# A change to a kernel

A Trainium2 kernel in raw Bass. Each change is traced through the code before it is run; then its result is given, and at the end why.

## The inputs

From the reference program:

~~~python
kernel_name = 'mk_decoder_postln_d1_seqx_r8_44c269'
~~~

The reference program's inputs, by name, type and shape:

~~~text
x: float32 [32, 64, 256]
ctx_512: float32 [32, 64, 64]
L0_attn_Wq: float32 [192, 256]
L0_attn_Wk: float32 [192, 256]
L0_attn_Wv: float32 [384, 256]
L0_attn_Wa: float32 [6, 256]
L0_attn_Wb: float32 [6, 256]
L0_attn_A_log: float32 [6]
L0_attn_dt_bias: float32 [6]
L0_attn_conv_q_w: float32 [192, 1, 4]
L0_attn_conv_k_w: float32 [192, 1, 4]
L0_attn_conv_v_w: float32 [384, 1, 4]
L0_attn_Wg: float32 [384, 256]
L0_attn_norm_w: float32 [64]
L0_attn_Wo: float32 [256, 384]
L0_xattn_q_norm_w: float32 [256]
L0_xattn_k_norm_w: float32 [64]
L0_xattn_w_out: float32 [256, 256]
L0_ffn_wa: float32 [256, 16]
L0_ffn_rg: float32 [16, 256, 128]
L0_ffn_rgb: float32 [16, 128]
L0_ffn_rw1: float32 [16, 256, 128]
L0_ffn_rb1: float32 [16, 128]
L0_ffn_rw2: float32 [16, 128, 256]
L0_ffn_rb2: float32 [16, 256]
L0_ffn_sg: float32 [2, 256, 128]
L0_ffn_sgb: float32 [2, 128]
L0_ffn_sw1: float32 [2, 256, 128]
L0_ffn_sb1: float32 [2, 128]
L0_ffn_sw2: float32 [2, 128, 256]
L0_ffn_sb2: float32 [2, 256]
~~~

## The kernel

This version passes the check below. Parts that the changes do not touch are left out, as marked.

~~~python
from contextlib import ExitStack
import numpy as np
import concourse.bass as bass
from concourse import mybir
F32 = mybir.dt.float32
BF16 = mybir.dt.bfloat16
U32 = mybir.dt.uint32
ALU = mybir.AluOpType
ACT = mybir.ActivationFunctionType
AXX = mybir.AxisListType.X
B, T, D = 32, 64, 256
NTOK = B * T
P = 128
NT = NTOK // P
KD = D // P
H, DK, DV = 6, 32, 64
HH = H // 2
KR = HH * DK
HV = H * DV
KSZ = 4
GT = 512
NG = NTOK // GT
SPG = GT // P
SEQG = GT // T
NCH = 7
ROWS = [KR] * 4 + [P] * 3
# ... lines 27 to 31 left out
E, SH, F = 16, 2, 128
NE = E + SH
NSLOT = 48
EW = 2 * KD * F + D
# ... lines 36 to 38 left out
C_ID = 0
# ... lines 40 to 52 left out
C_PRE = C_TILE + NSLOT
C_ONE = C_PRE + P
NCONST = C_ONE + P
def constants():
# ... lines 57 to 78 left out
    c[:, C_TILE:C_TILE + NSLOT] = np.arange(NSLOT)[None, :]
# ... lines 80 to 92 left out
def at(count):
    return count + HEAD
def alone(eng):
    eng.nop(nofuse=True)
# ... lines 97 to 101 left out
def build(nc, xt_d, x_d, ctx_d, consts_d, row_d, col_d, wc_d, wg_d, wo_d, wout_d, wa_d, wexp_d, bias_d, out_d):
    with ExitStack() as ctx:
# ... lines 104 to 106 left out
        def counted(engine, name):
            s = ctx.enter_context(nc.semaphore(name))
            engine_sems[engine].append(s)
            return s
# ... lines 111 to 117 left out
        bias_dr = nc.dram_tensor("bias_dr", [3, E * 2 * F + NE * D], BF16, kind="Internal").ap()
        slots_dr = nc.dram_tensor("slots_dr", [(NSLOT + 4) * P, D], F32, kind="Internal").ap()
        expert_dr = nc.dram_tensor("expert_dr", [NSLOT * P, D], F32, kind="Internal").ap()
        inverse_dr = nc.dram_tensor("inverse_dr", [B, 2, BL, 2, HH * BL], F32, kind="Internal").ap()
        BPC = (E * 2 * F + NE * D) // P
# ... lines 123 to 126 left out
        onesb = sb("onesb", P, BF16)
        negb = sb("negb", 2 * T, BF16)
        xT = sb("xT", KD * NTOK)
        xn = sb("xn", NT * D)
        arena = sb("arena", 4 * NTOK)
# ... lines 132 to 141 left out
        brow = sb("brow", E * 2 * F, BF16)
# ... lines 143 to 149 left out
        ident = consts[:, C_ID:C_ID + P]
        tmask = consts[:, C_TM:C_TM + T]
        ps = ctx.enter_context(nc.psum_tensor("ps", [P, 8, 512], F32))
        x3 = xn[:].rearrange("p (n d) -> p n d", d=D)
# ... lines 154 to 168 left out
        s_xt = [dma_sem(f"xt_in{g}") for g in range(NG)]
# ... lines 170 to 194 left out
        xs = work[:, 0:KD * GT].rearrange("p (k n) -> p k n", k=KD)
        ybuf = work[:, 1024:1024 + 4 * GT].rearrange("p (j n) -> p j n", j=4)
        vs = work[:, 3072:3072 + 3 * GT].rearrange("p (j n) -> p j n", j=3)
        sqs = work[:, 4608:4608 + 4 * GT].rearrange("p (j n) -> p j n", j=4)
        ssb = work[:, 6656:6656 + GT]
# ... lines 200 to 219 left out
        rb = arena[:, 0:HH * BL * BL].rearrange("p (h i t) -> p h i t", h=HH, i=BL)
        nb_flat = arena[:, HH * BL * BL:2 * HH * BL * BL]
# ... lines 222 to 226 left out
        def invert(eng, sem, h0, nh, tmp):
# ... lines 228 to 232 left out
            for k, t in enumerate(range(BL - 1, 0, -1)):
# ... lines 234 to 239 left out
                eng.tensor_tensor(nb[:, h0:h0 + nh, 0:t, t:BL], nb[:, h0:h0 + nh, 0:t, t:BL], prod,
                                  ALU.subtract).then_inc(sem, 1)
# ... lines 242 to 245 left out
        wsol = arena[:, 6144:6912].rearrange("p (u c) -> p u c", u=2)
        ysb = arena[:, 6912:7680].rearrange("p (u c) -> p u c", u=2)
# ... lines 248 to 284 left out
        kblk = arena[:, 0:4096].rearrange("p (u f h n) -> p u f h n", u=2, f=2, h=8)
        prob = arena[:, 4096:6144].rearrange("p (u f h k) -> p u f h k", u=2, f=2, h=8)
        probT = arena[:, 6144:8192].rearrange("p (u f c) -> p u f c", u=2, f=2)
# ... lines 288 to 300 left out
        sd2 = stats[:, 2 * NT:3 * NT]
# ... lines 302 to 323 left out
        s_sub = counted("dve", "shifted_scores_ready")
        s_exp = counted("act", "exponentials_ready")
        s_sum = counted("dve", "row_sums_step")
        s_pr = counted("dve", "probabilities_ready")
        s_pt = counted("pe", "probabilities_turned")
        s_pte = counted("act", "probabilities_turned_in_sbuf")
        s_pv = counted("pe", "softmax_outputs_ready")
        s_ove = counted("act", "softmax_outputs_in_sbuf")
        s_xp = counted("pe", "softmax_projected")
        s_xr2 = counted("dve", "second_residual_added")
# ... lines 334 to 340 stand in the diff
        s_ln2a = counted("act", "second_layernorm_deviation_ready")
        s_ln2d = counted("dve", "second_layernorm_scale_ready")
        x2T3 = xT3
        wres = vsg
# ... lines 345 to 352 stand in the diff
            return arena[:, 3072 + k * NT * E:3072 + (k + 1) * NT * E].rearrange("p (n e) -> p n e", e=E)
        elog, aff, lower, pick, pick2, spare, chosen, cum, cum2, slot = (route(k) for k in range(10))
        elog_flat = arena[:, 3072:3072 + NT * E]
        best = arena[:, 5632:5632 + 8 * NT].rearrange("p (k n) -> p k n", k=8)
        w_flat = arena[:, 5632 + 5 * NT:5632 + 7 * NT]
        byexp = arena[:, 5760:5760 + 8 * E].rearrange("p (k e) -> p k e", k=8)
        by_tile = arena[:, 6468:6468 + NSLOT * E].rearrange("p (j e) -> p j e", e=E)
        expert_f = arena[:, 7236:7236 + NSLOT]
        bn3 = arena[:, 7284:7332].rearrange("p (b t c) -> p b t c", b=2, t=4)
        mv3 = arena[:, 7332:7348].rearrange("p (b t c) -> p b t c", b=2, t=4)
        sd3 = arena[:, 7348:7356].rearrange("p (b t) -> p b t", b=2)
        ri3 = arena[:, 7356:7364].rearrange("p (b t) -> p b t", b=2)
        ob = arena[:, 0:2 * 4 * D].rearrange("p (b c) -> p b c", b=2)
        slots_i = sb("slots_i", 2 * NT, U32)
        idxs = sb("idxs", 2 * 8, U32)
        expert_i = sb("expert_i", NSLOT, U32)
        W4 = 4
        xg = work[:, 0:W4 * D].rearrange("p (v c) -> p v c", v=W4)
        xgT = work[:, 1024:1024 + W4 * D].rearrange("p (v k n) -> p v k n", v=W4, k=KD)
        geb = work[:, 2048:2048 + W4 * F].rearrange("p (v c) -> p v c", v=W4)
        yhb = work[:, 2560:2560 + W4 * F].rearrange("p (v c) -> p v c", v=W4)
        yTb = work[:, 3072:3072 + W4 * F].rearrange("p (v c) -> p v c", v=W4)
        yob = work[:, 3584:3584 + W4 * D].rearrange("p (v c) -> p v c", v=W4)
# ... lines 376 to 381 left out
        s_xg = [dma_sem(f"slot_rows_in{v}") for v in range(W4)]
        s_yout = [dma_sem(f"slot_rows_out{v}") for v in range(W4)]
# ... lines 384 to 390 left out
        s_xgt = counted("pe", "slot_rows_turned")
        s_xge = counted("act", "slot_rows_turned_in_sbuf")
        s_hh = counted("pe", "slot_hidden_ready")
        s_gg = counted("act", "slot_gate_ready")
        s_yh = counted("dve", "slot_product_ready")
        s_yt = counted("pe", "slot_product_turned")
        s_yte = counted("dve", "slot_product_turned_in_sbuf")
        s_yo = counted("pe", "slot_output_ready")
        s_yoe = counted("act", "slot_output_in_sbuf")
        s_f1 = counted("dve", "expert_rows_added")
        s_rw = dma_sem("router_weights_in")
# ... lines 402 to 408 stand in the diff
        s_ge = counted("act", "gate_branch_ready")
        s_yy = counted("dve", "hidden_product_ready")
        s_eot = counted("pe", "expert_output_tile_ready")
        s_ac = counted("dve", "expert_output_added")
        s_bn3 = counted("dve", "last_layernorm_stats_step")
        s_sd3 = counted("act", "last_layernorm_deviation_ready")
        s_ri3 = counted("dve", "last_layernorm_scale_ready")
        s_ob = counted("dve", "output_rows_ready")
        PIN = 4
        block = ctx.enter_context(nc.Block())
        @block.sync
        def _(sp):
            for v in range(W4):
                sp.sem_inc(s_yout[v], 16)
# ... lines 423 to 428 left out
            sp.dma_start(xT3[:, :, 0:GT], xt_d.rearrange("(k p) n -> p k n", k=KD)[:, :, 0:GT]).then_inc(s_xt[0], 16)
            sp.dma_start(wg3, wg_d.rearrange("(k p) c -> p k c", k=KD)).then_inc(s_wg, 16)
            sp.dma_start(wc3, wc_d.rearrange("(k p) c -> p k c", k=KD)).then_inc(s_wg, 16)
            for g in range(1, NG):
                sp.dma_start(xT3[:, :, g * GT:(g + 1) * GT],
                             xt_d.rearrange("(k p) n -> p k n", k=KD)[:, :, g * GT:(g + 1) * GT]).then_inc(s_xt[g], 16)
# ... lines 435 to 441 left out
            for j in range(NSLOT + 2):
                sp.dma_start(slots_dr[j * P:(j + 1) * P], zero[:]).then_inc(s_zero_in, 16)
# ... lines 444 to 446 left out
            sp.dma_start(brow[0:3, :], bias_dr[:, 0:E * 2 * F]).then_inc(s_brow, 16)
            with sp.Fori(0, NT // 2) as i:
# ... lines 449 to 472 left out
            with sp.Fori(0, NT // 4) as k:
# ... lines 474 to 484 left out
            with sp.Fori(0, NT // 2) as i:
# ... lines 486 to 491 left out
                                     ctx_d.rearrange("(n s k) c -> n k s c", s=2, k=T)[bass.ds(n, 1)]
                                     .rearrange("n k s c -> (n k) s c")).then_inc(s_vin[u], 16)
            sp.wait_ge(s_og, at(NT))
            sp.wait_ge(s_rsd, at(NT))
            for e in range(0, E, 4):
                sp.dma_start(wres[:, e * EW:(e + 4) * EW].rearrange("p (e c) -> p e c", e=4),
                             wexp_d[e:e + 4].rearrange("e p c -> p e c")).then_inc(s_wr, 16)
            sp.dma_start(wsh, wexp_d[E:NE].rearrange("e p c -> p e c")).then_inc(s_rw, 16)
            sp.dma_start(wab[:].rearrange("p (k e) -> p k e", k=KD),
                         wa_d.rearrange("(k p) e -> p k e", k=KD)).then_inc(s_rw, 16)
# ... lines 502 to 518 stand in the diff
                    sp.wait_ge(s_ob, at(m + 1))
                    sp.dma_start(out_d[bass.ds(m * 4 * P, 4 * P)].rearrange("(t p) d -> p t d", p=P),
                                 ob[:, b, :].rearrange("p (t d) -> p t d", t=4)).then_inc(s_out[b], 16)
# ... lines 522 to 528 stand in the diff
            pe.wait_ge(s_cst, 48)
            pe.wait_ge(s_wg, 32)
            for g in range(NG):
                pe.wait_ge(s_xt[g], 16)
            with pe.Fori(0, NG) as g:
                pe.wait_ge(s_xs, at(g + 1))
                alone(pe)
                for m in range(SPG):
                    pe.wait_ge(s_gev, at(SPG * g + m - 1))
                    alone(pe)
                    for k in range(KD):
# ... lines 540 to 542 left out
                def turn_values(j):
# ... lines 544 to 551 left out
                    for m in range(SPG):
                        mm = pe.transpose(ps[:, 6, m * P:(m + 1) * P], vs[:, j, m * P:(m + 1) * P], ident)
                    mm.then_inc(s_vtr, 1)
                for j in range(NCH):
                    pe.wait_ge(s_conv, at(bank_free(j, g)))
                    alone(pe)
                    for k in range(KD):
                        mm = pe.matmul(ps[0:ROWS[j], BANK[j], :], wc3[:, k, CH0[j]:CH0[j] + ROWS[j]],
                                       xT3[:, k, bass.ds(g * GT, GT)], start=(k == 0), stop=(k == KD - 1))
# ... lines 561 to 574 left out
                for m in range(SPG):
                    mm = pe.transpose(ps[:, 6, m * P:(m + 1) * P], ssb[:, m * P:(m + 1) * P], ident)
                mm.then_inc(s_sst, 1)
            pe.wait_ge(s_n2, at(NG))
            pe.wait_ge(s_gev, at(NT))
            pe.wait_ge(s_conv, at(NCH * NG))
            pe.wait_ge(s_idb, at(3))
            alone(pe)
            with pe.Fori(0, NT // 2) as i:
# ... lines 584 to 661 left out
            def turn_heads(i):
                for u in range(2):
# ... lines 664 to 666 left out
                    for k in range(3):
                        mm = pe.transpose(ps[:, 6 + u, k * P:(k + 1) * P], og[:, u, k * P:(k + 1) * P], ident)
# ... lines 669 to 688 left out
            with pe.Fori(0, NT // 4 - 1) as k:
# ... lines 690 to 697 left out
            def turn_keys_queries(i):
                for u in range(2):
# ... lines 700 to 702 left out
                    pe.wait_ge(s_xr2, at(n - 5))
                    alone(pe)
                    for w, src in enumerate((kx, qr)):
                        for f in range(2):
                            c = 2 * P * w + P * f
                            mm = pe.transpose(ps[:, u, c:c + P], src[:, u, f * P:(f + 1) * P], ident)
# ... lines 709 to 725 left out
            def turn_probabilities(i):
                for u in range(2):
                    n = 2 * i + u
                    for f in range(2):
# ... lines 730 to 732 left out
                        for c in range(4):
                            mm = pe.transpose(ps[:, 6 + f, c * P:(c + 1) * P],
                                              prob[:, u, f, 2 * c:2 * c + 2, :].rearrange("p h k -> p (h k)"), ident)
                        mm.then_inc(s_pt, 1)
            def attend_softmax(i, last=False):
                for u in range(2):
                    n = 2 * i + u
                    pe.wait_ge(s_vb, at(n + 1))
                    if not last:
# ... lines 742 to 763 left out
            with pe.Fori(0, NT // 2 - 2) as i:
                score(i + 1)
                turn_keys_queries(i + 2)
                turn_probabilities(i)
                attend_softmax(i)
                project_softmax(i)
            score(NT // 2 - 1)
            turn_probabilities(NT // 2 - 2)
            attend_softmax(NT // 2 - 2, last=True)
            project_softmax(NT // 2 - 2)
            turn_probabilities(NT // 2 - 1)
# ... lines 775 to 799 stand in the diff
                        pe.wait_ge(s_yy, at(SH * (g - 1) + e + 1))
                    for w in range(2):
                        for c in range(KD):
                            o = w * KD * F + c * F
                            mm = pe.matmul(ps[:, 2 * w + e, :], wsh[:, e, o:o + F], x2T3[:, c, g * GT:(g + 1) * GT],
                                           start=(c == 0), stop=(c == KD - 1))
                    mm.then_inc(s_h, 1)
            def shared_outputs(g):
                pe.wait_ge(s_yy, at(SH * (g + 1)))
                for t in range(SPG):
                    if g > 0:
                        pe.wait_ge(s_ac, at(SPG * (g - 1) + t + 1))
                    o = ps[:, 4 + t, 0:D]
                    for e in range(SH):
                        pe.matmul(o, onesb[0:3, :], brow2[0:3, (E + e) * D:(E + e + 1) * D], start=(e == 0), stop=False)
                    for e in range(SH):
# ... lines 816 to 824 stand in the diff
            pe.matmul(ps[:, 7, 0:NT * E], consts[:, C_ONE:C_ONE + P], chosen.rearrange("p n e -> p (n e)"),
                      start=True, stop=True).then_inc(s_pre, 1)
            shared_hidden(1)
            pe.wait_ge(s_slots, at(1))
            for g in range(NG):
                shared_outputs(g)
                if g + 2 < NG:
                    shared_hidden(g + 2)
            pe.wait_ge(s_ac, at(NT))
            pe.wait_ge(s_yy, at(SH * NG))
# ... lines 835 to 856 stand in the diff
                    for k in range(KD):
# ... lines 858 to 876 stand in the diff
            act.wait_ge(s_cst, 48)
            with act.Fori(0, NG) as g:
                def first_tap(j):
                    act.wait_ge(s_proj, at(NCH * g + j + 1))
                    act.wait_ge(s_silu, at(bank_free(j, g)))
                    act.activation(ybuf[0:ROWS[j], BANK[j], :], ps[0:ROWS[j], BANK[j], :], ACT.Copy,
                                   scale=taps[0:ROWS[j], j, KSZ - 1:KSZ]).then_inc(s_tap0, 1)
                def silu(j):
                    act.wait_ge(s_conv, at(NCH * g + j + 1))
                    if j < 4:
                        dst = arena[0:KR, bass.ds(g * GT + j * NTOK, GT)]
# ... lines 888 to 891 left out
                for m in range(SPG):
                    n = SPG * g + m
                    act.wait_ge(s_gmm, at(n + 1))
                    act.activation(sg[:, bass.ds(n * HV, HV)], ps[:, 4 + m % 2, 0:HV], ACT.Silu)
                    act.activation(ab[:, bass.ds(n * 2 * H, 2 * H)], ps[:, 4 + m % 2, HV:NGATE],
                                   ACT.Copy).then_inc(s_gev, 1)
# ... lines 898 to 904 left out
                act.activation(ssb, ps[:, 7, :], ACT.Copy).then_inc(s_ssev, 1)
                for j in range(3):
                    act.wait_ge(s_vtr, at(3 * g + j + 1))
                    act.activation(
                        vt[:, bass.ds(SPG * HV * g, SPG * HV)].rearrange("p (m c) -> p m c", m=SPG)[:, :, j * P:(j + 1) * P],
                        ps[:, 6, :].rearrange("p (m c) -> p m c", m=SPG), ACT.Copy).then_inc(s_vev, 1)
            a_t, b_t = tab(T_A), tab(T_B)
            act.wait_ge(s_gd, at(2))
            act.activation(a_t, a_t, ACT.Exp, scale=-1.0).then_inc(s_gk, 1)
            act.activation(b_t, ab3[:, :, H:2 * H], ACT.Exp, scale=-1.0).then_inc(s_gk, 1)
            act.activation(rowp[:, R_ALOG:R_ALOG + H], rowp[:, R_ALOG:R_ALOG + H], ACT.Exp).then_inc(s_gk, 1)
# ... lines 916 to 920 left out
            act.activation(tab(T_RQ).rearrange("p (n h) -> p n h", h=H), n23[:, :, 0:H],
                           ACT.Sqrt, scale=float(DK)).then_inc(s_gk, 1)
            with act.Fori(0, NT // 2) as i:
                for u in range(2):
                    n = 2 * i + u
                    act.wait_ge(s_kmm, at(n - 1))
                    for f in range(2):
                        ins = act.activation(kst[0:KR, u, f, :], arena[0:KR, bass.ds(n * P + (2 + f) * NTOK, P)], ACT.Copy)
# ... lines 929 to 931 left out
                    act.activation(est[:, u].rearrange("p h t -> p (h t)"), ps[:, u, 0:H * T], ACT.Exp).then_inc(s_e, 1)
            act.wait_ge(s_zero, at(2))
            act.wait_ge(s_kd, at(2))
            act.activation(rk, rk, ACT.Sqrt, bias=eps, scale=1.0 / CKV).then_inc(s_ka, 1)
            act.wait_ge(s_zero, at(3))
            def keep_solves(i):
                for u in range(2):
# ... lines 939 to 941 left out
                    act.activation(wsol[:, u, :], ps[:, u, 0:HV], ACT.Copy).then_inc(s_w, 1)
            def keep_coupling(i):
                for u in range(2):
# ... lines 945 to 947 left out
                    act.activation(ysb[:, u, :], ps[:, 2 + u, 0:HV], ACT.Copy).then_inc(s_y, 1)
            def head_roots(i):
                for u in range(2):
                    n = 2 * i + u
                    act.wait_ge(s_ms, at(n + 1))
                    act.activation(ms[:, u, :], ms[:, u, :], ACT.Sqrt, bias=eps, scale=1.0 / DV).then_inc(s_rms, 1)
            def keep_heads(i):
                for u in range(2):
# ... lines 956 to 958 left out
                    act.activation(ogT[:, u].rearrange("p k n -> p (k n)"), ps[:, 6 + u, 0:3 * P], ACT.Copy).then_inc(s_ote, 1)
# ... lines 960 to 967 left out
            with act.Fori(0, NT // 2 - 1) as i:
# ... lines 969 to 977 left out
            act.activation(rq_tab, rq_tab, ACT.Sqrt, bias=eps16, scale=float(HD)).then_inc(s_rqa, 1)
            def keep_keys_queries(i):
                for u in range(2):
# ... lines 981 to 984 left out
                    act.activation(kqT[:, u].rearrange("p w f n -> p (w f n)"), ps[:, u, :], ACT.Copy).then_inc(s_kqe, 1)
            def exponentials(i):
                for u in range(2):
                    n = 2 * i + u
                    for f in range(2):
                        act.wait_ge(s_sub, at(2 * n + f + 1))
                        alone(act)
                        act.activation(prob[:, u, f], prob[:, u, f], ACT.Exp,
                                       scale=rq_tab[:, bass.ds(n, 1)]).then_inc(s_exp, 1)
            def keep_probabilities(i):
                for u in range(2):
                    n = 2 * i + u
                    for f in range(2):
                        act.wait_ge(s_pt, at(2 * n + f + 1))
                        act.wait_ge(s_pv, at(n - 1))
                        act.activation(probT[:, u, f, :], ps[:, 6 + f, :], ACT.Copy).then_inc(s_pte, 1)
            def keep_attended(i):
                for u in range(2):
# ... lines 1003 to 1005 left out
                    act.activation(oT[:, u].rearrange("p f n -> p (f n)"), ps[:, u, 0:D], ACT.Copy).then_inc(s_ove, 1)
            def spread_keys(i):
                for u in range(2):
# ... lines 1009 to 1011 left out
                    act.activation(kx[:, u, :].rearrange("p (g r c) -> p g r c", g=NKV, r=4),
                                   over(krope[:, bass.ds(n * CKV, CKV)].rearrange("p (g c) -> p g c", g=NKV), 2, 4),
                                   ACT.Copy).then_inc(s_kx, 1)
# ... lines 1015 to 1019 left out
            keep_keys_queries(1)
            with act.Fori(0, NT // 2 - 2) as i:
                spread_keys(i + 2)
                keep_keys_queries(i + 2)
                keep_probabilities(i)
                exponentials(i + 1)
                keep_attended(i)
            keep_probabilities(NT // 2 - 2)
            exponentials(NT // 2 - 1)
            keep_attended(NT // 2 - 2)
            keep_probabilities(NT // 2 - 1)
# ... lines 1031 to 1054 stand in the diff
                if 1 <= g < NG - 1:
                    stage_rows(g + 1)
                for e in range(SH):
                    m = SH * g + e
                    act.wait_ge(s_h, at(m + 1))
                    if g > 0:
# ... lines 1061 to 1082 stand in the diff
                    act.wait_ge(s_bn3, at(8 * (m + 1)))
                    act.wait_ge(s_ri3, at(m - 1))
                    act.activation(sd3[:, b, :], mv3[:, b, :, 1], ACT.Sqrt, bias=eps).then_inc(s_sd3, 1)
        @block.vector
        def _(dve):
            start_counts(dve, "dve")
            dve.wait_ge(s_cst, 48)
            dve.memset(zero[:], 0.0).then_inc(s_bs, 1)
            dve.memset(onesb[:], 1.0).then_inc(s_idb, 1)
            dve.tensor_copy(idb[:], ident).then_inc(s_idb, 1)
            dve.tensor_copy(negb[:], consts[:, C_NEG:C_NEG + 2 * T]).then_inc(s_idb, 1)
            dve.wait_ge(s_brow, 16)
            for k in range(3):
                if k > 0:
                    dve.wait_ge(s_bs, at(2 * k))
                    dve.tensor_tensor(bsp[:, k * BPC:(k + 1) * BPC], bsp[:, (k - 1) * BPC:k * BPC],
                                      bsb[:, (k - 1) * BPC:k * BPC], ALU.subtract).then_inc(s_bs, 1)
                    dve.wait_ge(s_bs, at(2 * k + 1))
                dve.tensor_copy(bsb[:, k * BPC:(k + 1) * BPC], bsp[:, k * BPC:(k + 1) * BPC]).then_inc(s_bs, 1)
            with dve.Fori(0, NG) as g:
# ... lines 1103 to 1115 left out
                for f in range(2):
                    ins = dve.tensor_copy(
                        n2[:, bass.ds(SPG * 2 * H * g, SPG * 2 * H)].rearrange(
                            "p (m q f h) -> p m q f h", m=SPG, q=2, f=2)[:, :, :, f, :],
                        ps[:, 6, :].rearrange("p (m q f c) -> p m q f c", m=SPG, q=2, f=2)[:, :, :, f, 0:HH])
# ... lines 1121 to 1130 left out
            dve.wait_ge(s_n2, at(NG))
# ... lines 1132 to 1145 left out
            with dve.Fori(0, NT // 2) as i:
                for u in range(2):
                    n = 2 * i + u
                    dve.wait_ge(s_kmm, at(n - 1))
                    for f in range(2):
                        ins = dve.tensor_tensor(blk[0:KR, u, f, 1], over(arena[0:KR, bass.ds(n * P + f * NTOK, P)], 1, HH),
# ... lines 1152 to 1180 left out
            def finish_solution(i):
                for u in range(2):
                    n = 2 * i + u
                    dve.wait_ge(s_z, at(n + 1))
                    dve.tensor_tensor(wsol[:, u, :], wsol[:, u, :], ps[:, 4 + u, 0:HV], ALU.subtract).then_inc(s_w2, 1)
# ... lines 1186 to 1205 left out
            def add_residual(i):
                for u in range(2):
# ... lines 1208 to 1210 left out
                    dve.tensor_tensor(xr[:, u, :], ps[:, u, 0:D], xn[:, bass.ds(n * D, D)], ALU.add).then_inc(s_xr, 1)
# ... lines 1212 to 1220 left out
            def norm_rows(i):
                for u in range(2):
# ... lines 1223 to 1226 left out
                    dve.tensor_scalar(xn[:, bass.ds(n * D, D)], xr[:, u, :], mv[:, u, 0:1], rsd[:, u, :],
                                      ALU.subtract, ALU.mult).then_inc(s_x1, 1)
# ... lines 1229 to 1234 left out
            with dve.Fori(0, NT // 2 - 1) as i:
# ... lines 1236 to 1247 left out
            def shift_scores(i):
                for u in range(2):
                    n = 2 * i + u
                    for f in range(2):
# ... lines 1252 to 1256 left out
                        dve.tensor_tensor(prob[:, u, f], sc, over(mxs[:, u, f], 2, T), ALU.subtract).then_inc(s_sub, 1)
# ... lines 1258 to 1269 left out
            def add_softmax(i):
                for u in range(2):
# ... lines 1272 to 1274 left out
                    row = xn[:, bass.ds(n * D, D)]
                    dve.tensor_tensor(row, ps[:, u, D:2 * D], row, ALU.add).then_inc(s_xr2, 1)
                    dve.wait_ge(s_xr2, at(n + 1))
                    alone(dve)
                    dve.bn_stats(bn2[:, u, :], row).then_inc(s_bn2, 1)
# ... lines 1280 to 1282 left out
                    dve.wait_ge(s_bn2, at(2 * n + 2))
                    alone(dve)
                    dve.tensor_copy(mv2_flat[:, bass.ds(2 * n, 2)], mv2s[:, u, :]).then_inc(s_mv2, 1)
            shift_scores(0)
            with dve.Fori(0, NT // 2 - 1) as i:
                normalise(i)
                shift_scores(i + 1)
                add_softmax(i)
            normalise(NT // 2 - 1)
            add_softmax(NT // 2 - 1)
# ... lines 1293 to 1316 stand in the diff
            for k, sel in enumerate((pick, pick2)):
                routed(dve.tensor_reduce(best[:, k], left, AXX, ALU.max))
                routed(dve.tensor_tensor(lower, left, over(best[:, k], 2, E), ALU.is_lt))
                routed(dve.scalar_tensor_tensor(lower, lower, 64.0, iota, ALU.mult, ALU.add))
                routed(dve.tensor_reduce(best[:, 2], lower, AXX, ALU.min))
                routed(dve.tensor_tensor(sel, iota, over(best[:, 2], 2, E), ALU.is_equal))
                if k == 0:
                    routed(dve.scalar_tensor_tensor(spare, sel, -4.0, left, ALU.mult, ALU.add))
                    left = spare
            dve.tensor_tensor(chosen, pick, pick2, ALU.add).then_inc(s_mask, 1)
            def shared_products(g):
                for e in range(SH):
                    m = SH * g + e
                    dve.wait_ge(s_ge, at(m + 1))
                    if g > 0:
                        dve.wait_ge(s_eot, at(SPG * g))
                    dve.scalar_tensor_tensor(ybf[:, e, :], ps[:, 2 + e, :], colp[:, E + e + W_B1:E + e + W_B1 + 1],
                                             hbuf[:, e, :], ALU.add, ALU.mult).then_inc(s_yy, 1)
            def shared_sums(g):
                dve.wait_ge(s_xst, at(g + 1))
                for t in range(SPG):
                    n = SPG * g + t
                    dve.wait_ge(s_eot, at(n + 1))
                    row = xn[:, n * D:(n + 1) * D]
                    dve.scalar_tensor_tensor(row, row, 2.0, ps[:, 4 + t, 0:D], ALU.mult, ALU.add).then_inc(s_ac, 1)
            shared_products(0)
            dve.wait_ge(s_pre, at(1))
            routed(dve.tensor_copy(slot, ps[:, 6, 0:NT * E].rearrange("p (n e) -> p n e", e=E)))
            routed(dve.tensor_copy(cum, ps[:, 7, 0:NT * E].rearrange("p (n e) -> p n e", e=E)))
            routed(dve.tensor_tensor(slot, slot, cum, ALU.subtract))
# ... lines 1347 to 1355 left out
            routed(dve.tensor_tensor(spare, over(upto[:, NT - 1], 2, NT), over(consts[:, C_K128:C_K128 + NT], 1, E), ALU.is_gt))
            routed(dve.tensor_reduce(byexp[:, 0], spare, AXX, ALU.add))
            routed(dve.tensor_copy(byexp[:, 1], byexp[:, 0]))
            last = running_sum(byexp[:, 1], byexp[:, 2], E)
            routed(dve.tensor_tensor(byexp[:, 3], last, byexp[:, 0], ALU.subtract))
            routed(dve.tensor_scalar(byexp[:, 3], byexp[:, 3], float(P), None, ALU.mult))
            routed(dve.tensor_tensor(slot, slot, over(byexp[:, 3], 1, NT), ALU.add))
            for k, sel in enumerate((pick, pick2)):
                routed(dve.tensor_tensor(lower, sel, slot, ALU.mult))
                routed(dve.tensor_reduce(best[:, 3 + k], lower, AXX, ALU.add))
                routed(dve.tensor_copy(slots_i[:].rearrange("p (n k) -> p n k", k=2)[:, :, k], best[:, 3 + k]))
            routed(dve.tensor_tensor(by_tile, over(last, 1, NSLOT), over(consts[:, C_TILE:C_TILE + NSLOT], 2, E), ALU.is_le))
            routed(dve.tensor_reduce(expert_f, by_tile, AXX, ALU.add))
            routed(dve.tensor_scalar(expert_f, expert_f, float(E - 1), None, ALU.min))
            dve.tensor_copy(expert_i[:], expert_f).then_inc(s_slots, 1)
            routed(dve.tensor_tensor(best[:, 3], best[:, 0], best[:, 1], ALU.add))
# ... lines 1372 to 1393 stand in the diff
                for t in range(4):
                    n = 4 * m + t
                    row = xn[:, bass.ds(n * D, D)]
                    for k in range(2):
                        if k > 0:
                            dve.wait_ge(s_f1, at(2 * n + 1))
                        dve.scalar_tensor_tensor(row, got[:, b, 2 * t + k, :], w_flat[:, bass.ds(n + k * NT, 1)], row,
                                                 ALU.mult, ALU.add).then_inc(s_f1, 1)
                for t in range(4):
                    n = 4 * m + t
                    dve.wait_ge(s_f1, at(2 * n + 2))
                    alone(dve)
                    dve.bn_stats(bn3[:, b, t], xn[:, bass.ds(n * D, D)]).then_inc(s_bn3, 1)
# ... lines 1407 to 1411 left out
            def norm_last(i, b):
# ... lines 1413 to 1417 left out
                for t in range(4):
                    n = 4 * m + t
                    ins = dve.tensor_scalar(ob[:, b, t * D:(t + 1) * D], xn[:, bass.ds(n * D, D)], mv3[:, b, t, 0:1],
                                            ri3[:, b, t:t + 1], ALU.subtract, ALU.mult)
                ins.then_inc(s_ob, 1)
            with dve.Fori(0, NT // 8) as i:
# ... lines 1424 to 1428 left out
        def _(pool):
            start_counts(pool, "pool")
            pool.wait_ge(s_cst, 48)
            for g in range(NG):
# ... lines 1433 to 1436 left out
            for b in range(2):
                pool.dma_start(slots_dr[(NSLOT + 2 + b) * P:(NSLOT + 3 + b) * P], zero[:]).then_inc(s_scat[b], 16)
            with pool.Fori(0, NG) as g:
                pool.wait_ge(s_gmm, at(SPG * g))
                pool.tensor_copy(xs, xT3[:, :, bass.ds(g * GT, GT)]).then_inc(s_xs, 1)
                for j in range(4):
                    pool.wait_ge(s_silu, at(NCH * g + j + 1))
                    pool.wait_ge(s_ss, at(g))
                    src = arena[0:KR, bass.ds(g * GT + j * NTOK, GT)]
                    pool.tensor_tensor(sqs[0:KR, j, :], src, src, ALU.mult).then_inc(s_sq, 1)
            pool.wait_ge(s_gd, at(9))
            pool.wait_ge(s_ss, at(NG))
            with pool.Fori(0, NT // 2) as i:
                for u in range(2):
# ... lines 1451 to 1455 left out
                    for f in range(2):
                        ins = pool.tensor_tensor(blk[0:KR, u, f, 0],
                                                 over(arena[0:KR, bass.ds(n * P + (2 + f) * NTOK, P)], 1, HH),
# ... lines 1459 to 1510 left out
            with pool.Fori(0, NT // 2 - 1) as i:
# ... lines 1512 to 1518 left out
            def rotate_queries(i):
                for u in range(2):
# ... lines 1521 to 1523 left out
                    row = xn[:, bass.ds(n * D, D)]
                    pool.tensor_tensor(qt1[:, u, :], row, rope_q[0], ALU.mult)
                    for z in range(2):
                        ins = pool.tensor_tensor(qt2[:, u, :].rearrange(halves, h=NH, z=2)[:, :, z],
                                                 row.rearrange(halves, h=NH, z=2)[:, :, 1 - z],
# ... lines 1529 to 1554 left out
            with pool.Fori(0, NT // 2 - 1) as i:
# ... lines 1556 to 1560 left out
            pool.wait_ge(s_zero_in, 16 * (NSLOT + 2))
            with pool.Fori(0, NT // 8) as i:
                for b in range(2):
# ... lines 1564 to 1568 left out
                    for c in range(8):
                        pool.indirect_dma_start(
                            out=slots_dr, out_offset=bass.IndirectOffsetOnAxis(ap=idxs[:, 8 * b + c:8 * b + c + 1], axis=0),
                            in_=xst[:, b, c // 2 * D:(c // 2 + 1) * D], in_offset=None).then_inc(s_scat[b], 16)
            for v in range(W4):
                pool.wait_ge(s_yout[v], 16 * (NSLOT // W4) + 16)
            pool.wait_ge(s_yo, at(NSLOT))
            with pool.Fori(0, NT // 8) as i:
# ... lines 1577 to 1587 left out
def kernel(**inputs):
# ... lines 1589 to 1592 left out
    x = _np.ascontiguousarray(a["x"]).reshape(NTOK, D)
# ... lines 1594 to 1602 left out
    row = cat([a["L0_attn_A_log"], a["L0_attn_dt_bias"], a["L0_xattn_q_norm_w"], a["L0_xattn_k_norm_w"]])
# ... lines 1604 to 1606 left out
    lay = lambda w: w.reshape(-1, KD, P, F).transpose(0, 2, 1, 3).reshape(-1, P, KD * F)
    pair = lambda u, w: cat([u.reshape(-1, KD, P, F), w.reshape(-1, KD, P, F)], axis=3).transpose(0, 2, 1, 3).reshape(-1, P, 2 * KD * F)
    arrays = {
        "xt": x.T, "x": x, "ctx": a["ctx_512"].reshape(NTOK, CKV), "consts": constants(),
        "row": row.reshape(NROW), "col": col,
        "wc": cat([wq, wk, wv]).T, "wg": cat([a["L0_attn_Wg"], a["L0_attn_Wa"], a["L0_attn_Wb"]]).T,
        "wo": a["L0_attn_Wo"].T, "wout": a["L0_xattn_w_out"].T, "wa": a["L0_ffn_wa"],
        "wexp": cat([cat([pair(g[0:E], w1[0:E]), w2[0:E]], axis=2), cat([lay(g[E:NE]), lay(w1[E:NE]), w2[E:NE]], axis=2)]),
        "bias": cat([cat([a["L0_ffn_rgb"], a["L0_ffn_rb1"]], axis=1).reshape(-1), a["L0_ffn_rb2"].reshape(-1),
                     a["L0_ffn_sb2"].reshape(-1)]).reshape(P, (E * 2 * F + NE * D) // P),
# ... lines 1617 to 1619 left out
    for name in arrays:
        arrays[name] = _np.ascontiguousarray(arrays[name], dtype=_np.float32)
        args.append(nc.dram_tensor(name + "_dram", arrays[name].shape, F32, kind="ExternalInput").ap())
    out = nc.dram_tensor("out_dram", (NTOK, D), F32, kind="ExternalOutput").ap()
# ... lines 1624 to 1626 left out
~~~

## The check

Each version is built for the chip and then run in the instruction-level simulator with its race detector on. The run must end, and the outputs must be finite and agree with the reference within bounds. A version can fail by a data race, a semaphore race, a deadlock, NaN or inf, wrong values, a read of memory that it has not written, or a refusal by the build. The simulator fills memory that was never written with NaN and refuses most reads of bytes that still belong to an earlier tile.

## Change 1, to the kernel above

~~~diff
--- before.py
+++ after.py
@@ -334,7 +334,6 @@
         mv2s = work[:, 4460:4464].rearrange("p (u c) -> p u c", u=2)
         mv2_flat = stats[:, 0:2 * NT]
         s_mv2 = counted("dve", "second_layernorm_stats_kept")
-        s_x2c = counted("dve", "second_layernorm_rows_kept")
         s_bn2 = counted("dve", "second_layernorm_stats_step")
         s_rqa = counted("act", "query_scale_act_step")
         s_rqd = counted("dve", "query_scale_ready")
@@ -345,8 +344,7 @@
         wsh = work[:, 7768:7768 + SH * EW].rearrange("p (u c) -> p u c", u=SH)
         hbuf = arena[:, 0:2 * GT].rearrange("p (u c) -> p u c", u=2)
         ybf = arena[:, 1024:1024 + 2 * GT].rearrange("p (u c) -> p u c", u=2)
-        x2s = arena[:, 2048:2048 + 2 * D].rearrange("p (u c) -> p u c", u=2)
-        x2Ts = arena[:, 2560:2560 + 2 * D].rearrange("p (u k n) -> p u k n", u=2, k=KD)
+        logitT = arena[0:E, 0:NTOK]
         wab = sb("wab", KD * E)
         brow2 = work[:, 4608:4608 + NE * D // 2].bitcast(BF16)
         def route(k):
@@ -402,7 +400,9 @@
         s_x2 = counted("dve", "second_layernorm_done")
         s_x2t = counted("pe", "tokens_turned")
         s_x2e = counted("act", "tokens_turned_in_sbuf")
-        s_lg = counted("pe", "router_logits_ready")
+        s_lg = counted("pe", "router_logits_by_expert_ready")
+        s_lt = counted("act", "router_logits_by_expert_in_sbuf")
+        s_lgt = counted("pe", "router_logits_turned")
         s_el = counted("act", "router_exponentials_ready")
         s_rt = counted("dve", "routing_step")
         s_h = counted("pe", "hidden_ready")
@@ -502,17 +502,22 @@
             sp.dma_start(brow2[0:3, :], bias_dr[:, E * 2 * F:]).then_inc(s_rw, 16)
             for b in range(2):
                 sp.wait_ge(s_scat[b], 16 + 16 * NT)
-            for v in range(W4):
-                sp.dma_start(xg[:, v, :], slots_dr[v * P:(v + 1) * P]).then_inc(s_xg[v], 16)
-            with sp.Fori(0, NSLOT // W4) as i:
+            def load_rows(i):
                 for v in range(W4):
-                    j = W4 * i + v
-                    sp.wait_ge(s_xgt, at(j + 1))
-                    sp.dma_start(xg[:, v, :], slots_dr[bass.ds((j + W4) * P, P)]).then_inc(s_xg[v], 16)
+                    sp.wait_ge(s_xgt, at(W4 * (i - 1) + v + 1))
+                    sp.dma_start(xg[:, v, :], slots_dr[bass.ds((W4 * i + v) * P, P)]).then_inc(s_xg[v], 16)
+            def store_rows(i):
                 for v in range(W4):
                     j = W4 * i + v
                     sp.wait_ge(s_yoe, at(j + 1))
                     sp.dma_start(expert_dr[bass.ds(j * P, P)], yob[:, v, :]).then_inc(s_yout[v], 16)
+            load_rows(0)
+            load_rows(1)
+            with sp.Fori(0, NSLOT // W4 - 2) as i:
+                load_rows(i + 2)
+                store_rows(i)
+            store_rows(NSLOT // W4 - 2)
+            store_rows(NSLOT // W4 - 1)
             with sp.Fori(0, NT // 8) as i:
                 for b in range(2):
                     m = 2 * i + b
@@ -522,7 +527,7 @@
             for b in range(2):
                 sp.wait_ge(s_out[b], 16 * (NT // 8) + 16)
             for v in range(W4):
-                sp.wait_ge(s_xg[v], 16 * (NSLOT // W4 + 1))
+                sp.wait_ge(s_yout[v], 16 * (NSLOT // W4) + 16)
         @block.tensor
         def _(pe):
             start_counts(pe, "pe")
@@ -775,25 +780,30 @@
             attend_softmax(NT // 2 - 1, last=True)
             project_softmax(NT // 2 - 1)
             pe.wait_ge(s_rw, 48)
-            with pe.Fori(0, NT // 2) as i:
-                for u in range(2):
-                    n = 2 * i + u
-                    pe.wait_ge(s_x2, at(n + 1))
-                    pe.wait_ge(s_xr2, at(NT))
-                    pe.wait_ge(s_x2e, at(n - 1))
-                    alone(pe)
+            for g in range(NG + 2):
+                if g < NG:
+                    for t in range(SPG):
+                        n = SPG * g + t
+                        pe.wait_ge(s_x2, at(n + 1))
+                        if g > 0:
+                            pe.wait_ge(s_x2e, at(n - SPG + 1))
+                        for k in range(KD):
+                            mm = pe.transpose(ps[:, t, k * P:(k + 1) * P], xn[:, n * D + k * P:n * D + (k + 1) * P], ident)
+                        mm.then_inc(s_x2t, 1)
+                if 1 <= g <= NG:
+                    pe.wait_ge(s_x2e, at(SPG * g))
+                    if g > 2:
+                        pe.wait_ge(s_lt, at(g - 2))
                     for k in range(KD):
-                        mm = pe.transpose(ps[:, u, k * P:(k + 1) * P], x2s[:, u, k * P:(k + 1) * P], ident)
-                    mm.then_inc(s_x2t, 1)
-                for u in range(2):
-                    n = 2 * i + u
-                    pe.wait_ge(s_x2e, at(n + 1))
-                    pe.wait_ge(s_el, at(n - 1))
-                    alone(pe)
-                    for k in range(KD):
-                        mm = pe.matmul(ps[:, 2 + u, 0:E], x2Ts[:, u, k, :], wab[:, k * E:(k + 1) * E],
+                        mm = pe.matmul(ps[0:E, 4 + g % 2, :], wab[:, k * E:(k + 1) * E], x2T3[:, k, (g - 1) * GT:g * GT],
                                        start=(k == 0), stop=(k == KD - 1))
                     mm.then_inc(s_lg, 1)
+                if g >= 2:
+                    pe.wait_ge(s_lt, at(g - 1))
+                    for t in range(SPG):
+                        n = SPG * (g - 2) + t
+                        mm = pe.transpose(ps[:, 6, n * E:(n + 1) * E], logitT[:, n * P:(n + 1) * P], ident[0:E, 0:E])
+                    mm.then_inc(s_lgt, 1)
             def shared_hidden(g):
                 for e in range(SH):
                     if g > 0:
@@ -816,9 +826,8 @@
                         mm = pe.matmul(o, ybf[:, e, t * P:(t + 1) * P], wsh[:, e, 2 * KD * F:EW],
                                        start=False, stop=(e == SH - 1))
                     mm.then_inc(s_eot, 1)
-            pe.wait_ge(s_el, at(NT))
-            pe.wait_ge(s_x2e, at(NT))
             shared_hidden(0)
+            pe.wait_ge(s_el, at(1))
             pe.wait_ge(s_mask, at(1))
             pe.matmul(ps[:, 6, 0:NT * E], consts[:, C_PRE:C_PRE + P], chosen.rearrange("p n e -> p (n e)"),
                       start=True, stop=True)
@@ -835,22 +844,18 @@
             pe.wait_ge(s_wr, 64)
             pe.wait_ge(s_brow, 48)
             pe.wait_ge(s_slots, at(1))
-            with pe.Fori(0, NSLOT // W4) as i:
+            def turn_rows(i):
                 for v in range(W4):
-                    j = W4 * i + v
                     pe.wait_ge(s_xg[v], 16 * (i + 1))
-                    pe.wait_ge(s_yte, at(j - W4 + 1))
                     alone(pe)
                     for k in range(KD):
                         mm = pe.transpose(ps[:, 2 * v, k * P:(k + 1) * P], xg[:, v, k * P:(k + 1) * P], ident)
                     mm.then_inc(s_xgt, 1)
-                which = []
+            def hidden(i):
                 for v in range(W4):
                     j = W4 * i + v
                     e = pe.value_load(expert_i[0:1, bass.ds(j, 1)], min_val=0, max_val=E - 1)
-                    which.append(e)
                     pe.wait_ge(s_xge, at(j + 1))
-                    pe.wait_ge(s_yoe, at(j - W4 + 1))
                     alone(pe)
                     h = ps[:, 2 * v + 1, 0:2 * F]
                     pe.matmul(h, onesb[0:3, :], brow[0:3, bass.ds(e * (2 * F), 2 * F)], start=True, stop=False)
@@ -858,19 +863,33 @@
                         mm = pe.matmul(h, xgT[:, v, k, :],
                                        wres[:, bass.ds(e * EW + k * 2 * F, 2 * F)], start=False, stop=(k == KD - 1))
                     mm.then_inc(s_hh, 1)
+            def turn_products(i):
                 for v in range(W4):
                     j = W4 * i + v
                     pe.wait_ge(s_yh, at(j + 1))
+                    pe.wait_ge(s_yte, at(j - W4 + 1))
                     alone(pe)
                     pe.transpose(ps[:, 2 * v, 2 * P:3 * P], yhb[:, v, :], ident).then_inc(s_yt, 1)
+            def outputs(i):
                 for v in range(W4):
                     j = W4 * i + v
+                    e = pe.value_load(expert_i[0:1, bass.ds(j, 1)], min_val=0, max_val=E - 1)
                     pe.wait_ge(s_yte, at(j + 1))
+                    pe.wait_ge(s_yoe, at(j - W4 + 1))
                     alone(pe)
                     o = ps[:, 2 * v + 1, D:2 * D]
-                    pe.matmul(o, onesb[0:3, :], brow2[0:3, bass.ds(which[v] * D, D)], start=True, stop=False)
-                    pe.matmul(o, yTb[:, v, :], wres[:, bass.ds(which[v] * EW + 2 * KD * F, D)],
+                    pe.matmul(o, onesb[0:3, :], brow2[0:3, bass.ds(e * D, D)], start=True, stop=False)
+                    pe.matmul(o, yTb[:, v, :], wres[:, bass.ds(e * EW + 2 * KD * F, D)],
                               start=False, stop=True).then_inc(s_yo, 1)
+            turn_rows(0)
+            hidden(0)
+            with pe.Fori(0, NSLOT // W4 - 1) as i:
+                turn_rows(i + 1)
+                turn_products(i)
+                outputs(i)
+                hidden(i + 1)
+            turn_products(NSLOT // W4 - 1)
+            outputs(NSLOT // W4 - 1)
         @block.scalar
         def _(act):
             start_counts(act, "act")
@@ -1031,24 +1050,23 @@
             keep_attended(NT // 2 - 1)
             act.wait_ge(s_mv2, at(NT))
             act.activation(sd2, mv2[:, :, 1], ACT.Sqrt, bias=eps).then_inc(s_ln2a, 1)
-            with act.Fori(0, NT // 2) as i:
-                for u in range(2):
-                    n = 2 * i + u
-                    act.wait_ge(s_x2t, at(n + 1))
-                    act.wait_ge(s_lg, at(n - 1))
-                    src = ps[:, u, 0:D].rearrange("p (k n) -> p k n", k=KD)
-                    act.activation(x2Ts[:, u], src, ACT.Copy)
-                    act.activation(x2T3[:, :, bass.ds(n * P, P)], src, ACT.Copy).then_inc(s_x2e, 1)
-                for u in range(2):
-                    n = 2 * i + u
-                    act.wait_ge(s_lg, at(n + 1))
-                    alone(act)
-                    act.activation(elog_flat[:, bass.ds(n * E, E)], ps[:, 2 + u, 0:E], ACT.Exp, scale=-1.0).then_inc(s_el, 1)
+            for g in range(NG + 1):
+                if g < NG:
+                    for t in range(SPG):
+                        n = SPG * g + t
+                        act.wait_ge(s_x2t, at(n + 1))
+                        act.activation(x2T3[:, :, n * P:(n + 1) * P], ps[:, t, 0:D].rearrange("p (k n) -> p k n", k=KD),
+                                       ACT.Copy).then_inc(s_x2e, 1)
+                if g > 0:
+                    act.wait_ge(s_lg, at(g))
+                    act.activation(logitT[:, (g - 1) * GT:g * GT], ps[0:E, 4 + g % 2, :], ACT.Copy).then_inc(s_lt, 1)
+            act.wait_ge(s_lgt, at(NG))
+            act.activation(elog_flat, ps[:, 6, 0:NT * E], ACT.Exp, scale=-1.0).then_inc(s_el, 1)
             def stage_rows(m):
                 if m >= 2:
                     act.wait_ge(s_scat[m % 2], 128 * (m // 2) + 16)
                 act.activation(xst[:, m % 2, :], xn[:, m * 4 * D:(m + 1) * 4 * D], ACT.Copy).then_inc(s_xst, 1)
-            act.wait_ge(s_x2c, at(NT))
+            act.wait_ge(s_x2, at(NT))
             stage_rows(0)
             stage_rows(1)
             for g in range(NG):
@@ -1061,22 +1079,31 @@
                         act.wait_ge(s_yy, at(m - 1))
                     act.activation(hbuf[:, e, :], ps[:, e, :], ACT.Gelu,
                                    bias=colp[:, E + e + W_GB:E + e + W_GB + 1]).then_inc(s_ge, 1)
-            with act.Fori(0, NSLOT // W4) as i:
+            def keep_rows(i):
                 for v in range(W4):
                     j = W4 * i + v
                     act.wait_ge(s_xgt, at(j + 1))
                     act.wait_ge(s_hh, at(j - W4 + 1))
                     act.activation(xgT[:, v].rearrange("p k n -> p (k n)"), ps[:, 2 * v, 0:D], ACT.Copy).then_inc(s_xge, 1)
+            def gates(i):
                 for v in range(W4):
                     j = W4 * i + v
                     act.wait_ge(s_hh, at(j + 1))
                     act.wait_ge(s_yh, at(j - W4 + 1))
                     act.activation(geb[:, v, :], ps[:, 2 * v + 1, 0:F], ACT.Gelu).then_inc(s_gg, 1)
+            def keep_outputs(i):
                 for v in range(W4):
                     j = W4 * i + v
                     act.wait_ge(s_yo, at(j + 1))
                     act.wait_ge(s_yout[v], 16 * i + 16)
                     act.activation(yob[:, v, :], ps[:, 2 * v + 1, D:2 * D], ACT.Copy).then_inc(s_yoe, 1)
+            keep_rows(0)
+            gates(0)
+            with act.Fori(0, NSLOT // W4 - 1) as i:
+                keep_rows(i + 1)
+                keep_outputs(i)
+                gates(i + 1)
+            keep_outputs(NSLOT // W4 - 1)
             with act.Fori(0, NT // 8) as i:
                 for b in range(2):
                     m = 2 * i + b
@@ -1293,24 +1320,17 @@
             dve.wait_ge(s_ln2a, at(1))
             dve.reciprocal(sd2, sd2).then_inc(s_ln2d, 1)
             dve.wait_ge(s_ln2d, at(1))
-            with dve.Fori(0, NT // 2) as i:
-                for u in range(2):
-                    n = 2 * i + u
-                    row = xn[:, bass.ds(n * D, D)]
-                    dve.wait_ge(s_x2t, at(n - 1))
-                    dve.wait_ge(s_x2c, at(n - 1))
-                    dve.tensor_scalar(x2s[:, u, :], row, mv2_flat[:, bass.ds(2 * n, 1)], sd2[:, bass.ds(n, 1)],
-                                      ALU.subtract, ALU.mult).then_inc(s_x2, 1)
-                    dve.wait_ge(s_x2, at(n + 1))
-                    alone(dve)
-                    dve.tensor_copy(row, x2s[:, u, :]).then_inc(s_x2c, 1)
+            for n in range(NT):
+                row = xn[:, n * D:(n + 1) * D]
+                dve.tensor_scalar(row, row, mv2_flat[:, 2 * n:2 * n + 1], sd2[:, n:n + 1],
+                                  ALU.subtract, ALU.mult).then_inc(s_x2, 1)
             steps = [0]
             def routed(ins):
                 ins.then_inc(s_rt, 1)
                 steps[0] += 1
                 dve.wait_ge(s_rt, at(steps[0]))
             iota = over(consts[:, C_IOTA:C_IOTA + E], 1, NT)
-            dve.wait_ge(s_el, at(NT))
+            dve.wait_ge(s_el, at(1))
             routed(dve.tensor_scalar(aff, elog, 1.0, None, ALU.add))
             routed(dve.reciprocal(aff, aff))
             left = aff
@@ -1372,22 +1392,28 @@
             routed(dve.reciprocal(best[:, 4], best[:, 3]))
             for k in range(2):
                 routed(dve.tensor_tensor(best[:, 5 + k], best[:, k], best[:, 4], ALU.mult))
-            dve.wait_ge(s_x2c, at(NT))
+            dve.wait_ge(s_x2t, at(NT))
             for g in range(NG):
                 shared_sums(g)
                 if g + 1 < NG:
                     shared_products(g + 1)
-            with dve.Fori(0, NSLOT // W4) as i:
+            def products(i):
                 for v in range(W4):
                     j = W4 * i + v
                     dve.wait_ge(s_gg, at(j + 1))
                     dve.wait_ge(s_yt, at(j - W4 + 1))
                     dve.tensor_tensor(yhb[:, v, :], ps[:, 2 * v + 1, F:2 * F], geb[:, v, :], ALU.mult).then_inc(s_yh, 1)
+            def keep_products(i):
                 for v in range(W4):
                     j = W4 * i + v
                     dve.wait_ge(s_yt, at(j + 1))
                     dve.wait_ge(s_yo, at(j - W4 + 1))
                     dve.tensor_copy(yTb[:, v, :], ps[:, 2 * v, 2 * P:3 * P]).then_inc(s_yte, 1)
+            products(0)
+            with dve.Fori(0, NSLOT // W4 - 1) as i:
+                keep_products(i)
+                products(i + 1)
+            keep_products(NSLOT // W4 - 1)
             def weigh_rows(i, b):
                 m = 2 * i + b
                 dve.wait_ge(s_got[b], 128 * (i + 1))
~~~

### Trace

**Step 1. Hunks in order.**
1. `s_x2c` is removed.
2. `x2s` and `x2Ts` are removed; `logitT = arena[0:E, 0:NTOK]` is added (16 partitions, columns 0..2047, aliasing `hbuf`, `ybf`, `kblk`, `ob`).
3. `s_lt` (act) and `s_lgt` (pe) are added.
4. SP: slot loads and stores become `load_rows`/`store_rows`, with loads two trips ahead.
5. SP: the final wait moves from `s_xg` to `s_yout`.
6. PE router: unrolled over g. Transposes of `xn` go to banks 0-3, logits to banks 4/5, turned logits to bank 6. The `s_xr2` wait goes.
7. PE: the `s_el(NT)` and `s_x2e(NT)` waits go; `s_el(1)` follows `shared_hidden(0)`.
8. PE slot loop: split into four functions. The `s_yte` wait moves from `turn_rows` to `turn_products`, the `s_yoe` wait from `hidden` to `outputs`.
9. ACT router: copies into `x2T3` and `logitT`, then one Exp. `s_x2c` becomes `s_x2`.
10. ACT slot loop: order keep_rows(i+1), keep_outputs(i), gates(i+1).
11. DVE: layernorm in place on `xn`; `s_el(1)`.
12. DVE: `s_x2c(NT)` becomes `s_x2t(NT)`; slot loop split into `products` and `keep_products`.

Constants: NT=16, NG=4, SPG=4, W4=4, NSLOT/W4=12, P=128, F=128, D=256.

**Step 2. Router counts.** `s_x2` reaches 16 and `s_x2t` reaches 16.
- PE g=1 waits `s_x2e` 1..4 for banks 0-3, then `s_x2e` 4, writes bank 5, and sets `s_lg`=1. ACT g=1 first copies n=4..7, which PE has already turned, waits `s_lg` 1, and reads bank 4+1%2=5. The banks match.
- PE g=2 writes bank 4. g=3 rewrites bank 5 behind `s_lt` at(1), and g=4 rewrites bank 4 behind `s_lt` at(2).
- The turn for g≥2 waits `s_lt` at(g-1): 1..4, and ACT produces 4. `s_lgt` reaches 4 = NG.

Every wait is met, so the router has no cycle.

**Step 3. Dropped `s_xr2` wait.** Could bank 0 still be read by `add_softmax`? `s_x2` follows `s_ln2d`, `s_ln2a` and `s_mv2` at(16). `s_mv2` follows `dve.wait_ge(s_xr2, at(n + 1))` for every n. ACT's `keep_attended` precedes its Sqrt. The chain replaces the wait.

The same chain puts all softmax uses of `kblk` (arena 0..4095) before the first `logitT` write, since the scores feed `s_xr2`.

**Step 4. New operands.**
- The logits matmul has lhsT [128,16], rhs [128,512] and output [16,512], which is one fp32 bank.
- The transpose takes [16,128] with `ident[0:16,0:16]` and writes [128,16] fp32 at columns 16n, with 256 columns in all.
- `logitT` columns (g-1)·512..g·512 are written before `s_lt` g, and PE reads exactly those columns after that count.
- Bank 6 is read by ACT only after `s_lgt` 4, and is rewritten only after `pe.wait_ge(s_el, at(1))`.

These are legal and written before they are read.

**Step 5. `shared_hidden(0)` and the aliases.**
- PE has passed `s_x2e` at(16) at g=4, so banks 0-3 are free and `x2T3` is complete.
- `hbuf` overwrites `logitT` after ACT's `s_lgt` 4 wait, which covers the transposes that read it. ACT's own earlier writes there are covered through `s_lt` and `s_lgt`.
- `ybf` follows `s_ge`, which is later still.
- Banks 4-7 for `shared_outputs` come after `s_lt` at(4) and `s_slots`.
- `shared_sums` rewrites `xn` behind `s_x2t` at(16), and `s_x2t` follows `s_x2`.

No unordered pair is found here.

**Step 6. SP loads.**
- `load_rows(0)` waits `s_xgt` at(-3..0). The old code uses the same offsets through `at(j - W4 + 1)`, so `at` absorbs them.
- `load_rows(1)` waits at(1..4), and the last trip i=9 loads block 11 at at(41..44).
- There are twelve loads, and PE's last wait is 16·12=192.
- Load i+1 on `s_xg[v]` is issued only after PE turned block i, so one DMA is in flight per semaphore.
- Store i sits behind load i+2, which needs turn_rows(i+1). That needs only load i+1. `keep_outputs(i)` needs store i-1, which is issued after load i+1. No cycle arises.
- The final `s_yout` value is 16+192=208, matching the wait.

**Step 7. Address reuse in bank 2v+1.**
- `hidden(i+1)` rewrites columns 0:256. It follows `turn_products(i)`, which waited `s_yh` for all v, and `s_yh` follows `s_gg`.
- `hidden(i+1)` waits `s_xge` at(j+5), so `xgT` is ready.
- `turn_rows(i+1)` rewrites bank 2v columns 0:256 after `hidden(i)` waited `s_xge` at(j+1).

By address, everything is ordered.

**Step 8. Bank 2v+1 by bank: does `hidden(i+1)` meet `keep_outputs(i)`?** The Trainium skill, PSUM — Partial Sum Buffer, states that two engines on one bank × quadrant collide even on disjoint columns. Trip i=0, v=0:
- PE `outputs(0)` writes `ps[:,1,256:512]` and sets `s_yo`=1, then handles v=1..3.
- `hidden(1)` v=0 waits only `pe.wait_ge(s_xge, at(5))` and writes `ps[:,1,0:256]`.
- ACT raises `s_xge` 5 in `keep_rows(1)`, which precedes `keep_outputs(0)` in its stream.
- `keep_outputs(0)` v=0 reads `ps[:,1,256:512]` after `s_yo` 1 and `s_yout[0]` 16.

The removed `pe.wait_ge(s_yoe, at(j - W4 + 1))` in `hidden` (at(1) here) was the line that ordered this pair. It now stands in `outputs`, where it guards the previous trip only. All 128 partitions of bank 1 are written by PE and read by ACT with no order between them. The values would survive if the accesses did not overlap, because `start=True` clears bits and not data.

**Step 9. Bank 2v: `keep_rows(i+1)` against `turn_products(i)` and `keep_products(i)`.** Trip 0, v=0:
- `turn_rows(1)` writes bank 0 columns 0:256 and sets `s_xgt`=5.
- ACT `keep_rows(1)` waits `s_xgt` 5 and `s_hh` 1, then reads bank 0.
- PE `turn_products(0)` waits `s_yh` 1 and `s_yte` at(-3), then writes bank 0 columns 256:384. `s_yh` 1 follows `gates(0)`, which precedes `keep_rows(1)`, so it says nothing about that read.
- DVE `keep_products(0)` then reads bank 0, also unordered with ACT's read.

In the old order, `s_yh` j+1 came after `s_hh` j+1 and so after `s_xge` j+1, which closed this. Here it is open, and it comes earlier in the trip than the pair in step 8.

Does `turn_rows(i+1)` collide with `keep_products(i-1)`? `outputs(i-1)` waited `s_yte` for all v, so that pair is ordered.

**Step 10. Last trips.** `hidden(11)` meets `keep_outputs(10)` in the same way. The epilogue counts `s_yt`, `s_yte`, `s_yo` and `s_yoe` each reach 48. The pool's waits for 208 and at(48) are met.

**Step 11. Weighing.** The build, the counts and the address-level order hold, so neither a deadlock nor an unwritten read follows. Two cross-engine pairs on one PSUM bank are unordered on every trip of the slot loop. The first met is ACT's read of bank 0 in `keep_rows(1)` against PE's `turn_products(0)` write, followed by `hidden(1)` against `keep_outputs(0)` on bank 1. Whether the detector tracks banks or bytes is something the Trainium skill does not say; by bytes alone the version would pass. The old code kept a bank-only wait (`s_yoe` before the hidden matmul), and that wait is now gone. The forecast is a data race by PSUM bank conflict.

Verdict before the run: it fails with a data race (chance of passing: 30 in 100).

### Result

The version failed with a data race.

~~~text
PsumBankConflict: PSUM bank conflict (core 0): Activation READ(ps) and the earlier PE WRITE(ps) both use PSUM bank 0, partitions 0-31, and nothing orders them: the earlier instruction is PE instruction #2079 and engine Activation is only synchronized with PE instructions through #2072.
Prior Instruction I-2306 :  PE Matmult out=[dt.float32@ps_set+256:[[4096, 128], [1, 128]]] in=[dt.float32@consts_set:[[893, 128], [1, 128]], dt.float32@work_set+2560:[[12288, 128], [1, 128]]] start_tensor_calc=True stop_tensor_calc=True is_transpose=True tile_size=(128, 128) tile_position=(0, 0)  update:S[slot_product_turned]++1
Current Instruction I-3548 : ACT Activation wait:S[slot_hidden_ready]>=R[Activation_tmp_3545] out=[dt.float32@work_set+1024:[[12288, 128], [1, 256]]] in=[dt.float32@ps_set:[[4096, 128], [1, 256]], 0, 1, 0] func=ActivationFunctionType.Copy  update:S[slot_rows_turned_in_sbuf]++1
~~~

## Trying a fix

Step 9 found it: PE #2079 is `turn_products(0)`, v=0, writing bank 0 from column 256; I-3548 is `keep_rows(1)`, v=0, which knows PE only through #2072. Step 8's pair on bank 2v+1 is the same slip. Each needs a PE wait on ACT's read.

~~~diff
--- before.py
+++ after.py
@@ -857,4 +857,5 @@
                     e = pe.value_load(expert_i[0:1, bass.ds(j, 1)], min_val=0, max_val=E - 1)
                     pe.wait_ge(s_xge, at(j + 1))
+                    pe.wait_ge(s_yoe, at(j - W4 + 1))
                     alone(pe)
                     h = ps[:, 2 * v + 1, 0:2 * F]
@@ -886,4 +887,5 @@
             with pe.Fori(0, NSLOT // W4 - 1) as i:
                 turn_rows(i + 1)
+                pe.wait_ge(s_xge, at(W4 * (i + 2)))
                 turn_products(i)
                 outputs(i)
~~~

Once `keep_rows(i + 1)` is counted, `turn_products(i)` starts, and `s_yt` carries that order to DVE's `keep_products(i)`. `hidden(i + 1)` now follows `keep_outputs(i)`. Both waits look backwards: the first needs only `turn_rows(i + 1)` and `hidden(i)`, the second `outputs(i)` and the previous store, so no cycle arises; the largest new counts are 48 and 44, both reached. The remaining risk is a fault later in left-out lines, so passing is likely. Chance of passing: 88 in 100.

The patched version passed the check.

The pass confirms both waits together; neither hunk ran alone, so the need for `s_yoe` in `hidden` rests on the code (not run on a chip). The patch cures the fault but orders more than it must. Its `s_xge` wait covers four slots; inside the loop, `at(j + W4 + 1)` per slot would suffice (not run), but in the epilogue's `turn_products` it would ask for counts 49 to 52, which never come. The `s_yoe` wait in `outputs` is now redundant. "Each needs a PE wait" is too strict: with `turn_products(i)` ahead of `turn_rows(i + 1)`, `s_xgt` would order the reported pair, as in the old loop. "needs only" is false: ACT's stream also puts `gates(i)`, with its `s_yh` wait, and `keep_outputs(i - 1)` before `keep_rows(i + 1)`. Neither depends on the new wait of that trip, so the conclusion that no cycle arises holds.

## Why change 1 failed

The rule, from the message and the Trainium skill, PSUM — Partial Sum Buffer: two engines on one bank × quadrant must be ordered, even on disjoint columns. Before the change, PE turned a trip's products before it turned the next trip's rows, so the `s_xgt` count that ACT's row copy waited for came after the product write. The change put `turn_rows(i + 1)` ahead of `turn_products(i)`, and that order was lost. That page reports `PSUM_COLLISION` and wrong reads, so a run on a chip would go wrong wherever the two accesses overlap in time (not run).

The trace in hindsight. Step 9 decided it, naming the reported bank 0 pair, and step 11 ranked that pair first. Step 9 is false in "which closed this": the `s_xge` of the same slot ordered a trip's row copy before that trip's product write, while the reported pair crosses trips and was closed by PE's order and `s_xgt`. For DVE's `keep_products` PE's old `s_yte` waits before a trip's output matmuls, which came before the next trip's row transposes, closed it, with `s_xgt`.

Step 11 is false in "bank-only wait"; "now gone" is true of `hidden`, where the wait no longer stood in the failing version. The old `s_yoe` wait also preceded the rewrite of `ps[:, 2 * v + 1, D:2 * D]`, whose matmuls had no `s_yoe` wait of their own, and the change moved it into `outputs`. It belongs to the step 8 pair, which the failing run did not report. Step 11 is also false in counting two pairs: ACT's `keep_rows(i + 1)` against DVE's `keep_products(i)`, named in step 9, is a third, and the pairs lie on two banks of a slot.

Step 8 is false in calling that wait the line that ordered the pair. In the old loop ScalarE raised `s_xge` of a trip after its output copies of the trip before, so `pe.wait_ge(s_xge, at(j + 1))` ordered the pair as well. Placing `keep_rows(i + 1)` ahead of `keep_outputs(i)` removed that order.

Step 6 is false in "That needs only load i+1": PE's stream also puts `outputs(i - 1)` and `hidden(i)`, with their waits on DVE and ACT, before `turn_rows(i + 1)`. Its conclusion that no cycle arises holds.

The message settles the doubt in step 11: the detector tracks banks. Step 3 rested on left-out softmax lines and step 6 on the unprinted `HEAD`; the patched version keeps those router and SP lines and passes.

To carry over. When a loop is software-pipelined so that stages of different trips interleave, list the users of each PSUM bank × quadrant across engines in the new order and find the wait, or chain of waits, that orders each neighbouring pair on different engines. Disjoint columns of one bank × quadrant do not replace that wait.
